# A change to a kernel

A Trainium2 kernel in Tile. Each change is traced through the code before it is run; then its result is given, and at the end why.

## The inputs

From the reference program:

~~~python
kernel_name = 'mk_perceiver_d2_seqx_r4_71cb23'
~~~

The reference program's inputs, by name, type and shape:

~~~text
x: float32 [2, 256, 256]
ctx_512: float32 [2, 4096, 128]
L0_xattn_Wq: float32 [256, 256]
L0_xattn_Wkv: float32 [512, 128]
L0_xattn_Wo: float32 [256, 256]
L0_attn_conv_w: float32 [256, 1, 4]
L0_attn_conv_b: float32 [256]
L0_attn_A: float32 [256, 16]
L0_attn_Bp_w: float32 [16, 256]
L0_attn_Bp_b: float32 [16]
L0_attn_Cp_w: float32 [16, 256]
L0_attn_Cp_b: float32 [16]
L0_attn_D: float32 [256]
L0_attn_gate_w: float32 [256, 256]
L0_attn_gate_b: float32 [256]
L0_attn_out_w: float32 [256, 256]
L0_attn_out_b: float32 [256]
L0_attn_ln_g: float32 [256]
L0_attn_ln_b: float32 [256]
L0_ffn_w_freq_real: float32 [256, 256]
L0_ffn_w_freq_imag: float32 [256, 256]
L0_ffn_bias: float32 [256]
L1_xattn_Wq: float32 [256, 256]
L1_xattn_bq: float32 [256]
L1_xattn_Wk: float32 [128, 256]
L1_xattn_bk: float32 [256]
L1_xattn_Wv: float32 [128, 256]
L1_xattn_bv: float32 [256]
L1_attn_wq: float32 [256, 256]
L1_attn_bq: float32 [256]
L1_attn_wk: float32 [256, 256]
L1_attn_bk: float32 [256]
L1_attn_wv: float32 [256, 256]
L1_attn_bv: float32 [256]
L1_attn_wo: float32 [256, 256]
L1_attn_bo: float32 [256]
L1_ffn_W1: float32 [8, 1024, 256]
L1_ffn_W2: float32 [8, 256, 1024]
L1_ffn_Wr: float32 [8, 256]
~~~

## The kernel

This version passes the check below. Parts that the changes do not touch are left out, as marked.

~~~python
import math
from contextlib import ExitStack
from itertools import chain
import concourse.bass as bass
import concourse.tile as tile
from concourse import mybir
from concourse.masks import make_identity
F32 = mybir.dt.float32
AF = mybir.ActivationFunctionType
ALU = mybir.AluOpType
AX = mybir.AxisListType
P = 128
B, NQ, D = 2, 256, 256
NT = B * NQ // P
NC, CD = 4096, 128
H, DH = 16, 16
NG = 4
VW = DH + 1
NS = 16
E, FF = 8, 1024
NF = FF // P
TOP_Q = min(NQ, max(1, int(math.log(NQ))))
TOP_E = 2
EPS = 1e-5
BOUND = 1e30
LOWEST = -3.0e38
ORDER = "".join(
# ... lines 28 to 40 left out
def perceiver(tc: tile.TileContext, d: dict, out: bass.AP):
    with ExitStack() as ctx:
        again = layers(ctx, tc, d, out, general=False)
    with tc.If(again > 0):
        with ExitStack() as ctx:
            layers(ctx, tc, d, out, general=True)
def layers(ctx: ExitStack, tc: tile.TileContext, d: dict, out: bass.AP, general: bool):
    nc = tc.nc
    pool = lambda name, bufs: tc.tile_pool(name=name, bufs=bufs)
    const = ctx.enter_context(pool("const", 1))
    acts = ctx.enter_context(pool("acts", 1))
    small = ctx.enter_context(pool("small", 4))
    big = ctx.enter_context(pool("big", 1))
    first_banks = ExitStack()
    psum = lambda name, bufs: first_banks.enter_context(
        tc.tile_pool(name=name, bufs=bufs, space=bass.MemoryType.PSUM)
    )
    pools = {"": psum("ps0", 8)}
    def bank(name):
        return pools[""].tile([P, 512], F32, tag="bank", name=name)
    def large(tag, name):
        return big.tile([P, 4096], F32, tag=tag, name=name)
    def banks(name):
        return pools["pairs"].tile([P, 2, 512], F32, tag="banks", name=name)
    ident = const.tile([P, P], F32, tag="ident", name="ident")
    make_identity(nc, ident)
    negm = const.tile([P, 2, 4, 32], F32, tag="negm", name="negm")
    nc.gpsimd.memset(negm, 0.0)
    def load(name, shape, src, eng=None):
        t = const.tile(shape, F32, tag=name, name=name)
        (eng or nc.sync).dma_start(out=t, in_=src)
        return t
    def load_w(name, eng=None):
        src = d[name]
        k, n = src.shape
        return load(name, [P, k // P, n], src.rearrange("(c p) n -> p c n", p=P), eng)
    x = const.tile([P, NT, D], F32, tag="x", name="x")
    ctxT = [large(f"ctx{b}", f"ctxT{b}") for b in range(B)]
    def load_x(b):
        nc.sync.dma_start(
            out=x[:, 2 * b : 2 * b + 2, :], in_=d["x"][b * NQ : (b + 1) * NQ].rearrange("(t p) e -> p t e", p=P)
        )
    def load_ctxT(b, c, eng):
        s = slice(c * NC // 4, (c + 1) * NC // 4)
        eng.dma_start(out=ctxT[b][:, s], in_=d["ctxT"][b, :, s])
    load_x(0)
    wk0 = load_w("l0_wk", nc.scalar)
    load_ctxT(0, 0, nc.sync)
    wq0 = const.tile([P, 2, NG * P], F32, tag="l0_wq", name="l0_wq")
# ... lines 90 to 92 left out
    for c in range(1, 4):
        load_ctxT(0, c, nc.sync)
    nc.sync.dma_start(out=wq0[:, :, P:], in_=wq_src[:, :, P:])
    load_x(1)
    one0 = const.tile([P, 1], F32, tag="one0", name="one0")
    nc.gpsimd.memset(one0, 0.0)
    for j in range(4):
        nc.gpsimd.memset(one0[32 * j : 32 * j + 1, :], 1.0)
    cols = const.tile([P, 2, d["cols"].shape[1]], F32, tag="cols", name="cols")
    wo0, bcw, gate_w, out_w, x1_wq, x1_wkT, x1_wv, a1_wq, a1_wk, a1_wv, a1_wo, wr = (
        const.tile([P, d[n].shape[0] // P, d[n].shape[1]], F32, tag=n, name=n)
# ... lines 104 to 108 left out
    bcb = const.tile([P, 2 * NS], F32, tag="l0_bcb", name="l0_bcb")
    nrow = d["rows"].shape[0]
    rows = const.tile([P, nrow, D], F32, tag="rows", name="rows")
    a1_qb = const.tile([P, NG], F32, tag="a1_qb", name="a1_qb")
    a1_kb = const.tile([P, NG], F32, tag="a1_kb", name="a1_kb")
    def late(t, *src):
        def load(behind):
            nc.gpsimd.tensor_copy(t[:, 0, :1] if len(t.shape) == 3 else t[:, :1], behind)
            for o, i in src:
                nc.gpsimd.dma_start(out=o, in_=i)
        return load
    def ctxT1(c):
        o = ctxT[1][:, c * NC // 4 : (c + 1) * NC // 4]
        return late(o, (o, d["ctxT"][1, :, c * NC // 4 : (c + 1) * NC // 4]))
    LATE = [ctxT1(c) for c in range(4)] + [
# ... lines 124 to 141 left out
        def __init__(self, engine):
            self.engine = engine
        def __getattr__(self, name):
            def call(*args, **kw):
                i = getattr(self.engine, name)(*args, **kw)
                return tc.keep_in_program_order(i) if in_order[0] else i
            return call
    te, ve, se = Engine(nc.tensor), Engine(nc.vector), Engine(nc.scalar)
    def rstd_of(mv):
        n = mv.shape[1]
        r = small.tile([P, n], F32, tag="rstd", name="rstd")
        ve.tensor_scalar_add(r, mv[:, :, 1], EPS)
        ve.reciprocal(r, r)
        yield
        se.activation(r, r, AF.Sqrt)
        yield
        return r
    def rstd_by_vector(mv):
        n = mv.shape[1]
        v = small.tile([P, n], F32, tag="rstd", name="var")
        r = small.tile([P, n], F32, tag="rstd", name="rstd")
        t = small.tile([P, n], F32, tag="rstd", name="rt")
# ... lines 164 to 167 left out
        for _ in range(4):
# ... lines 169 to 173 left out
    def normalised(src, dst, rstd_of=rstd_of):
        n = src.shape[1]
        st = small.tile([P, n, 6], F32, tag="bnst", name="bnst")
        mv = small.tile([P, n, 2], F32, tag="bnmv", name="bnmv")
        for t in range(n):
            ve.bn_stats(st[:, t, :], src[:, t, :])
            ve.bn_aggr(mv[:, t, :], st[:, t, :])
            yield
        r = yield from rstd_of(mv)
        for t in range(n):
            ve.tensor_scalar(
                dst[:, t, :], src[:, t, :], mv[:, t, 0:1], r[:, t : t + 1], ALU.subtract, ALU.mult
            )
            yield
    def turned(src, dst, ps):
        for c in range(2):
            for t in range(2):
                te.transpose(
                    ps[:, c * NQ + t * P : c * NQ + (t + 1) * P], src[:, t, c * P : (c + 1) * P], ident
                )
        yield
        se.copy(dst.rearrange("p c n -> p (c n)"), ps)
        yield
    XN = lambda b: acts.tile([P, 2, D], F32, tag=f"xn{b}", name=f"xn{b}")
    XNT = lambda b: acts.tile([P, 2, NQ], F32, tag=f"xnT{b}", name=f"xnT{b}")
    def of(b):
        return x[:, 2 * b : 2 * b + 2, :]
    def project(ps, w, cs, src):
        for c in range(2):
            te.matmul(ps, lhsT=w[:, c, cs], rhs=src[:, c, :], start=(c == 0), stop=(c == 1))
    def project_rows(ps, src, t, w):
        for c in range(2):
            te.matmul(
                ps, lhsT=src[:, c, t * P : (t + 1) * P], rhs=w[:, c, :], start=(c == 0), stop=(c == 1)
            )
    def lowest_of(m, negm):
        for qt in range(2):
            ve.tensor_scalar_mul(negm[:, qt, :, 0], m(qt), -1.0)
    def lower(q, negm, ps):
        for qt in range(2):
            te.transpose(
                ps[:, qt * P : (qt + 1) * P], negm[:, qt, :, :].rearrange("p j r -> p (j r)"), ident
            )
        yield
        ve.tensor_tensor(q, q, ps[:, :NQ], ALU.add)
        yield
    def add_rows(b, src, w, bank):
        srcT = XNT(b)
        yield from turned(src, srcT, bank("ps_tr"))
        ps = bank("ps_wo")
        for t in range(2):
            project_rows(ps[:, t * D : (t + 1) * D], srcT, t, w)
            yield
        ve.tensor_tensor(of(b), of(b), ps.rearrange("p (t e) -> p t e", t=2), ALU.add)
        yield
    NB = 2 * E - 1
    ALWAYS = E + 4
    DIRECT = 3
    STORED = ALWAYS - 2
    route = ctx.enter_context(pool("route", 1))
    above = route.tile([P, P], F32, tag="above", name="above")
    ones = route.tile([P, P], F32, tag="ones", name="ones")
    first_slot = route.tile([P, E], F32, tag="first_slot", name="first_slot")
    rank = route.tile([P, E], F32, tag="rank", name="rank")
    further = route.tile([P, E - 1], F32, tag="further", name="further")
    dram = ctx.enter_context(tc.tile_pool(name="dram", bufs=1, space=bass.MemoryType.DRAM))
    x_slots = dram.tile([NB * P, D], F32, tag="x_slots", name="x_slots")
    y_slots = dram.tile([STORED * P, D], F32, tag="y_slots", name="y_slots")
    def route_constants(zeros):
        nc.gpsimd.memset(above, 1.0)
        nc.gpsimd.affine_select(
            out=above, in_=above, pattern=[[1, P]], compare_op=ALU.is_gt, fill=0.0, base=0, channel_multiplier=-1
        )
        nc.gpsimd.memset(ones, 1.0)
        for t, step, base in ((first_slot, P, 0), (rank, -1, E), (further, 1, 0)):
            nc.gpsimd.iota(
                t, pattern=[[step, t.shape[1]]], base=base, channel_multiplier=0, allow_small_or_imprecise_dtypes=True
            )
        nc.gpsimd.memset(zeros, 0.0)
        for k in range(NB):
            nc.gpsimd.dma_start(out=x_slots[k * P : (k + 1) * P, :], in_=zeros)
    spectral = const.tile([P, 2, D], F32, tag="l0_wk", name="spectral")
    decay = const.tile([P, 2, NS], F32, tag="decay", name="decay")
    sp, U, STATE = {}, {}, {}
    def spectral_loads():
        m = large("K0", "sp").rearrange("p (i c n) -> p i c n", i=8, c=2)
        for i, name in enumerate(("wr", "wi", "cos", "sin", "ncos", "reT", "nimT")):
            sp[name] = m[:, i, :, :]
            if i < 4:
                nc.sync.dma_start(out=sp[name], in_=d["l0_" + name].rearrange("(c p) n -> p c n", p=P))
    def spectral_matrix(bank):
        def product(terms, dst, scale):
            ps = bank("ps_f")
            for i in range(2):
                for n, (l, r) in enumerate(terms):
                    for c in range(2):
                        te.matmul(
                            ps[:, i * D : (i + 1) * D], lhsT=l[:, c, i * P : (i + 1) * P], rhs=r[:, c, :],
                            start=(n == 0 and c == 0), stop=(n == len(terms) - 1 and c == 1),
                        )
                    yield
            se.mul(dst.rearrange("p i n -> p (i n)"), ps, scale)
            yield
# ... lines 277 to 283 left out
    qk_b = const.tile([P, 4], F32, tag="qk_b", name="qk_b")
    def context_maps(bank):
        ps = bank("ps_wqT")
# ... lines 287 to 294 left out
        ps = bank("ps_maps")
# ... lines 296 to 315 left out
    def state_prologue(b, bank):
# ... lines 317 to 319 left out
        xnT = XNT(b)
        yield from turned(xn, xnT, bank("ps_tr"))
        yield
        main = large("P", "states") if b else big.tile([P, 4368], F32, tag="V0", name="states")
# ... lines 324 to 353 left out
        if b == 0:
            minus = small.tile([P, 2, 2], F32, tag="minus", name="minus")
# ... lines 356 to 380 left out
        ps = bank("ps_ut")
# ... lines 382 to 397 left out
    def state_loop(b, bank, by_vector):
# ... lines 399 to 401 left out
        IN = {}
        def weighted(n):
            for t in range(2):
                se.mul(a["ub"][n % 2][:, t, :], ut[:, t, :], bcT[:, t, n : n + 1])
        def into(n):
            IN[n] = bank("ps_in")
            for t in range(2):
                for c in range(2):
                    te.transpose(
                        IN[n][:, c * NQ + t * P : c * NQ + (t + 1) * P],
                        a["ub"][n % 2][:, t, c * P : (c + 1) * P], ident,
                    )
        def scan(n):
            for c in range(2):
                ve.tensor_tensor_scan(
                    a["h"][n % 3][:, c, :], decay[:, c, n : n + 1].to_broadcast([P, NQ]),
                    IN[n][:, c * NQ : (c + 1) * NQ], 0.0, ALU.mult, ALU.add,
                )
# ... lines 420 to 435 left out
        def summed(n):
            if by_vector < 2:
                te.matmul(yps[:, :D], lhsT=ident, rhs=a["hc"][n % 2], start=(n == 0), stop=(n == NS - 1))
# ... lines 439 to 468 left out
    def state_epilogue(b, bank):
# ... lines 470 to 475 left out
        ps = bank("ps_y0")
# ... lines 477 to 490 left out
        st = small.tile([P, 2, 6], F32, tag="bnst", name="bnst")
        mv = small.tile([P, 2, 2], F32, tag="bnmv", name="bnmv")
        ps = bank("ps_z")
# ... lines 494 to 516 left out
        xnT = XNT(b)
# ... lines 518 to 520 left out
        ps = bank("ps_s")
# ... lines 522 to 527 left out
    def context_rows(b):
        nat[b] = large("K0" if b else "Q", f"nat{b}").rearrange("p (k c) -> p k c", c=CD)
        nc.sync.dma_start(out=nat[b], in_=d["ctx"][b].rearrange("(k p) c -> p k c", p=P))
    def context_scores(b, bank):
        xn = XN(b)
        yield from normalised(of(b), xn)
        xnT = XNT(b)
        yield from turned(xn, xnT, bank("ps_tr"))
        qk = XN(b)[:, 0, :]
        ps = bank("ps_qk")
# ... lines 538 to 542 left out
        qb = small.tile([P, 2], F32, tag="qb", name="qb")
        ps = bank("ps_qb")
# ... lines 545 to 554 left out
        rec = small.tile([P, 2], F32, tag="rec", name="rec")
        X1[b] = pr, rec
        exps = []
        def scores(t):
            p = pr[t]
            mp = small.tile([P, NC // 512], F32, tag="mp1", name="mp1")
            for c in range(NC // 512):
                ps = bank("ps_s1")
                s = slice(c * 512, (c + 1) * 512)
                te.matmul(ps, lhsT=qk[:, t * P : (t + 1) * P], rhs=ctxT[b][:, s], start=True, stop=True)
                yield
                ve.tensor_scalar(p[:, s], ps, 1.0, None, ALU.mult, ALU.max, accum_out=mp[:, c : c + 1])
                yield
                if c % 2 and exps:
                    exps.pop(0)()
                    yield
            m = small.tile([P, 1], F32, tag="m1", name="m1")
            ve.reduce_max(m, mp, axis=AX.X)
            ve.tensor_add(m, m, qb[:, t : t + 1])
            nb = small.tile([P, 1], F32, tag="nb", name="nb")
            ve.tensor_sub(nb, qb[:, t : t + 1], m)
            parts = small.tile([P, 4], F32, tag="rsp", name="rsp")
            for c in range(4):
                s = slice(c * NC // 4, (c + 1) * NC // 4)
                exps.append(
                    lambda s=s, c=c: se.activation(p[:, s], p[:, s], AF.Exp, bias=nb, accum_out=parts[:, c : c + 1])
                )
            return parts
# ... lines 583 to 592 left out
    def context_sums(b, bank):
        pr, rec = X1[b]
        ve.tensor_tensor(of(b), of(b), rows[:, X1_BV, :].unsqueeze(1).to_broadcast([P, 2, D]), ALU.add)
        av = bank("av1")
        waiting = None
        def weigh(k2, pT):
            for c in range(2):
                k = 2 * k2 + c
                te.matmul(
                    av[:, :NQ], lhsT=nat[b][:, k, :], rhs=pT[:, c, :], start=(k == 0), stop=(k == NC // P - 1)
                )
# ... lines 604 to 626 left out
        ps = bank("ps_o1")
# ... lines 628 to 639 left out
    def self_attention(b, bank):
        xn = XN(b)
        yield from normalised(of(b), xn)
        xnT = XNT(b)
        yield from turned(xn, xnT, bank("ps_tr"))
        exps = large("P" if b else "K1", "aexps")
        rest = big.tile([P, 4368], F32, tag="V0" if b else "V1", name="arest")
        QT = [rest[:, g * NQ : (g + 1) * NQ] for g in range(NG)]
        KT = [rest[:, (NG + g) * NQ : (NG + g + 1) * NQ] for g in range(NG)]
        sums = [rest[:, (2 * NG + g) * NQ : (2 * NG + g + 1) * NQ] for g in range(NG)]
        at = 3 * NG * NQ
# ... lines 651 to 668 left out
        ps = bank("ps_av")
# ... lines 670 to 680 left out
        def first(g, j0):
            ps = [bank("ps_am") for _ in range(2)]
            def half(qt):
                for jj in range(2):
                    r = slice(32 * (j0 + jj), 32 * (j0 + jj) + 32)
                    te.matmul(
                        ps[jj][:, qt * NQ : (qt + 1) * NQ], lhsT=QT[g][r, qt * P : (qt + 1) * P], rhs=KT[g][r, :],
                        start=True, stop=True,
                    )
            def done():
                for jj in range(2):
                    ve.reduce_max(
                        m[:, :, 4 * g + j0 + jj], ps[jj].rearrange("p (q k) -> p q k", q=2), axis=AX.X
                    )
                    yield
            return half, done
        def second(g, j0, p):
            sc = [bank("asc") for _ in range(2)]
            def half(kc):
                for jj in range(2):
                    r = slice(32 * (j0 + jj), 32 * (j0 + jj) + 32)
                    te.matmul(
                        sc[jj][:, kc * NQ : (kc + 1) * NQ], lhsT=KT[g][r, kc * P : (kc + 1) * P], rhs=QT[g][r, :],
                        start=True, stop=True,
                    )
            def done():
                for jj in range(2):
                    se.activation(p[:, j0 + jj, :], sc[jj], AF.Exp)
                    yield
            return half, done
        def weigh(g, p):
            av = bank("aav")
            for kc in range(2):
                for j in range(4):
                    te.matmul(
                        av[32 * j : 32 * j + 32, :NQ],
                        lhsT=vt[:, kc, (4 * g + j) * VW : (4 * g + j) * VW + 32],
                        rhs=p[:, j, kc * NQ : (kc + 1) * NQ],
                        start=(kc == 0),
                        stop=(kc == 1),
                    )
            yield
            ve.tensor_copy(sums[g], av[:, :NQ])
            yield
        pe = lambda g: exps[:, g % 2 * 2048 : (g % 2 + 1) * 2048].rearrange("p (j n) -> p j n", j=4)
        mask = small.tile([P, 2, H], F32, tag="mask", name="mask")
        o_all = acts.tile([P, 2, D], F32, tag=f"O{b}", name="aO")
        tail = small.tile([H, 8], F32, tag="lowest", name="lowest")
        nc.gpsimd.memset(tail, LOWEST)
        def choice():
# ... lines 731 to 738 left out
            top = small.tile([H, 8], F32, tag="top", name="top")
# ... lines 740 to 751 left out
        def chosen(g):
# ... lines 753 to 757 left out
            f = small.tile([P, 2, 4], F32, tag="af", name="af")
# ... lines 759 to 767 left out
        for n in range(NG + 3):
# ... lines 769 to 787 left out
            if one_pass:
                lowest_of(lambda qt: m[:, qt, 4 * n : 4 * n + 4], neg)
                yield
            if 0 <= n - 3:
                yield from weigh(n - 3, pe(n - 3))
            if n == NG:
                ve.tensor_tensor(of(b), of(b), rows[:, A1_BO, :].unsqueeze(1).to_broadcast([P, 2, D]), ALU.add)
                yield
            if n == NG + 1:
                yield from chosen(0)
                yield
            if n == NG + 2:
                for g in range(1, NG):
                    yield from chosen(g)
                    yield
        for _ in choosing:
            yield
        yield from add_rows(b, o_all, a1_wo, bank)
    O = [acts.tile([P, 2, D], F32, tag=f"O{b}", name=f"O{b}") for b in range(B)]
# ... lines 807 to 809 left out
    QT = [qk[:, g * NT * P : (g + 1) * NT * P] for g in range(NG)]
    KCS = [qk[:, (NG + i) * 512 : (NG + i + 1) * 512] for i in range(4)]
    head = large("V1", "head")
    if not general:
        KCS += [head[:, 2048 + i * 512 : 2048 + (i + 1) * 512] for i in range(4)]
    XNS = {}
    def normal(b):
        if b:
            xn, xnT = XN(1), XNT(0)
        else:
            xn = head[:, : 2 * D].rearrange("p (t e) -> p t e", t=2)
            xnT = head[:, 2 * D : 4 * D].rearrange("p (c n) -> p c n", c=2)
        for _ in normalised(of(b), xn, rstd_by_vector if b else rstd_of):
            yield
        ps = bank("ps_tr")
        for c in range(2):
            for t in range(2):
                te.transpose(ps[:, c * NQ + t * P : c * NQ + (t + 1) * P], xn[:, t, c * P : (c + 1) * P], ident)
        ve.tensor_copy(xnT.rearrange("p c n -> p (c n)"), ps)
        XNS[b] = xnT
    def queries(g, b):
        ps = bank("ps_q")
        project(ps[:, :NQ], wq0, slice(g * P, (g + 1) * P), XNS[b])
        ve.tensor_scalar_mul(QT[g][:, b * NQ : (b + 1) * NQ], ps[:, :NQ], DH**-0.5)
    groups = [(b, g) for b in range(B) for g in range(NG)]
    NK = NC // P
    STEPS = NK // 2
    HW = 8 * VW
    chunks = NC // 512
    SEEN = 256
    VT, KC, AV = {}, {}, {}
    KB = [large(f"K{i}", f"KB{i}") for i in range(3)]
    wkc = one.tile([P, H * DH], F32, tag="wkc", name="wkc")
    def blank(i, first=0):
        for c in range(first, NC, 1024):
            n = min(1024, NC - c)
            nc.gpsimd.tensor_copy(KB[i][:, c : c + n], one0.to_broadcast([P, n]))
    def keys(h2, c, copy):
        b, half = divmod(h2, 2)
        ps = bank("ps_k")
        te.matmul(
            ps, lhsT=wkc[:, half * P : (half + 1) * P], rhs=ctxT[b][:, c * 512 : (c + 1) * 512],
            start=True, stop=True,
        )
        KC[h2, c] = KCS[c if h2 == 0 and not general else (h2 * chunks + c) % 4]
        copy(KC[h2, c], ps)
    def place(G, c):
        kc = KC[G // 2, c]
        for j in range(4):
            at = 64 * (G % 2) + 16 * j
            nc.sync.dma_start(
                out=KB[G % 3][32 * j + 1 : 32 * j + 1 + DH, c * 512 : (c + 1) * 512], in_=kc[at : at + DH, :]
            )
    def values_of(h2, k4, copy):
        b, half = divmod(h2, 2)
        if k4 == 0:
            vt = big.tile([P, NK * HW + 16], F32, tag=f"V{half}", name="V")
            nc.gpsimd.memset(vt[:, NK * HW :], 0.0)
            nc.gpsimd.memset(vt[:, : NK * HW].rearrange("p (k r) -> p k r", r=VW)[:, :, DH], 1.0)
            VT[h2] = vt
        ps = bank("ps_v")
        for c in range(4):
            k = (4 * k4 + c) * P
            te.matmul(
                ps[:, c * P : (c + 1) * P],
                lhsT=ctxT[b][:, k : k + P],
                rhs=wv0[:, 0, half * P : (half + 1) * P],
                start=True,
                stop=True,
            )
        copy(
            VT[h2][:, 4 * k4 * HW : 4 * (k4 + 1) * HW].rearrange("p (k r) -> p k r", r=VW)[:, :, :DH],
            ps.rearrange("p (k r) -> p k r", r=DH),
        )
    def greatest(G):
        b, g = groups[G]
        m = None
        for k in range(0, NC if general else SEEN, SEEN):
            two = [banks("ps_1") for _ in range(2)]
            for qt in range(2):
                for j in range(4):
                    r = slice(32 * j, 32 * j + 32)
                    te.matmul(
                        two[j // 2][:, j % 2, qt * SEEN : (qt + 1) * SEEN],
                        lhsT=QT[g][r, (2 * b + qt) * P : (2 * b + qt + 1) * P],
                        rhs=KB[G % 3][r, k : k + SEEN],
                        start=True,
                        stop=True,
                    )
            mp = small.tile([P, 4, 2], F32, tag="mp", name="mp")
            for i in range(2):
                ve.reduce_max(
                    mp[:, 2 * i : 2 * i + 2, :], two[i].rearrange("p j (q n) -> p j q n", q=2), axis=AX.X
                )
            if m is not None:
                ve.tensor_tensor(mp, mp, m, ALU.max)
            m = mp
            yield
        lowest_of(lambda qt: m[:, :, qt], negm)
        yield
        for _ in lower(QT[g][:, b * NQ : (b + 1) * NQ], negm, bank("ps_negm")):
            pass
    def scores(n, p):
        G, kp = divmod(n, STEPS)
        b, g = groups[G]
        two = [banks("ps_2") for _ in range(2)]
        for c in range(2):
            k = (2 * kp + c) * P
            for j in range(4):
                r = slice(32 * j, 32 * j + 32)
                te.matmul(
                    two[j // 2][:, j % 2, c * NQ : (c + 1) * NQ],
                    lhsT=KB[G % 3][r, k : k + P],
                    rhs=QT[g][r, b * NQ : (b + 1) * NQ],
                    start=True,
                    stop=True,
                )
        for k in range(2):
            se.activation(p[:, 2 * k : 2 * k + 2, :], two[k], AF.Exp)
    def weigh(n, p):
        G, kp = divmod(n, STEPS)
        b, g = groups[G]
        vt = VT[2 * b + g // 2]
        if kp == 0:
            AV[G] = pools["sums"].tile([P, 512], F32, tag="av", name="av")
        for c in range(2):
            for j in range(4):
                at = (2 * kp + c) * HW + (4 * (g % 2) + j) * VW
                te.matmul(
                    AV[G][32 * j : 32 * j + 32, :NQ],
                    lhsT=vt[:, at : at + 32],
                    rhs=p[:, j, c * NQ : (c + 1) * NQ],
                    start=(kp == 0 and c == 0),
                    stop=(kp == STEPS - 1 and c == 1),
                )
        if kp == STEPS - 1:
            av = AV[G]
            AV[G] = XNT(1)[:, 0, :] if G % 2 else one.tile([P, NQ], F32, tag="av", name="av")
            ve.tensor_copy(AV[G], av[:, :NQ])
    def finished(G):
        b, g = groups[G]
        ps = bank("ps_o")
        for qt in range(2):
            te.transpose(ps[:, qt * P : (qt + 1) * P], AV[G][:, qt * P : (qt + 1) * P], ident)
        o = ps[:, : 2 * P].rearrange("p (q j r) -> p q j r", q=2, r=32)[:, :, :, :VW]
        if not general:
            two = XN(0)[:, :, : 8 * VW].rearrange("p i (q j r) -> p i q j r", q=2, r=VW)
            whole, o, same = o, two[:, 0], two[:, 1]
            ve.tensor_scalar(o, whole, BOUND, -BOUND, ALU.min, ALU.max)
            ve.tensor_tensor(same, o, whole, ALU.is_equal)
            ve.tensor_reduce(bounded[:, G : G + 1], same, axis=AX.XYZ, op=ALU.min)
        f = small.tile([P, 2, 4], F32, tag="af", name="f")
        ve.reciprocal(f, o[:, :, :, DH])
        ve.tensor_tensor(
            O[b][:, :, 4 * DH * g : 4 * DH * (g + 1)].rearrange("p q (j r) -> p q j r", r=DH),
            o[:, :, :, :DH],
            f.unsqueeze(3).to_broadcast([P, 2, 4, DH]),
            ALU.mult,
        )
    NM = STEPS * len(groups)
    exps = large("P", "exps")
    P_OF = lambda n: exps[:, n % 2 * 2048 : (n % 2 + 1) * 2048].rearrange("p (j n) -> p j n", j=4)
    bounded = const.tile([P, len(groups)], F32, tag="bounded", name="bounded")
    made = {}
    def at(n, *what):
        made.setdefault(n, []).append(what)
    def run(steps):
        for _ in steps:
            pass
    def first_keys():
        ps = bank("ps_k")
        te.matmul(ps, lhsT=wk0[:, 0, :P], rhs=ctxT[0][:, :512], start=True, stop=True)
        se.copy(
            wkc.rearrange("p (h r) -> p h r", r=DH),
            wk0[:, 0, :].rearrange("p (h r) -> p h r", r=32)[:, :, 1 : 1 + DH],
        )
        se.activation(KB[0][:, :512], ps, AF.Identity, bias=one0)
    def steady_banks():
        pools[""] = psum("ps1", 1)
        pools["pairs"] = psum("ps2", 3)
        pools["sums"] = psum("psa", 1)
    blank(0, 512)
    if general:
        first_banks.close()
        steady_banks()
# ... lines 995 to 997 left out
        first_keys()
        blank(1)
        blank(2)
        for b in range(B):
            run(normal(b))
            for g in range(NG):
                queries(g, b)
        for G in range(len(groups)):
            if G % 2 == 0:
                for c in range(chunks):
                    keys(G // 2, c, ve.tensor_copy)
                    for k in range(2):
                        if (G, c, k) != (0, 0, 0):
                            place(G + k, c)
                for k4 in range(NK // 4):
                    values_of(G // 2, k4, ve.tensor_copy)
            run(greatest(G))
            for n in range(G * STEPS, (G + 1) * STEPS):
                scores(n, P_OF(n))
# ... lines 1017 to 1019 left out
    else:
        for c in range(4, chunks):
            at(c - 4, keys, 0, c, ve.tensor_copy)
            at(c - 4, place, 0, c)
            at(c - 3, values_of, 0, c, ve.tensor_copy)
        for c in range(chunks):
            at(2 + c, place, 1, c)
        for h2 in range(1, B * 2):
            for c in range(chunks):
                n = STEPS * (2 * h2 - 1) + 2 * c
                at(n, keys, h2, c, ve.tensor_copy)
                at(n, place, 2 * h2, c)
                at(n + 1, place, 2 * h2 + 1, c)
                n += 1 if h2 == 1 else 2 - STEPS
                at(n, values_of, h2, c, ve.tensor_copy)
        for g in range(1, NG):
            at(2 * g + 4, queries, g, 0)
        at(40, lambda: run(normal(1)))
        for g in range(NG):
            at(44 + 2 * g, queries, g, 1)
        for i, f in enumerate(LATE):
            at(20 + i, lambda f=f, i=i: f(P_OF(20 + i)[:, 3, :1]))
        at(50, route_constants, O[1][:, 0, :])
        at(NM - STEPS - 4, spectral_loads)
        in_order[0] = True
        first_keys()
        keys(0, 0, se.copy)
        run(normal(0))
        keys(0, 1, se.copy)
        place(0, 1)
        values_of(0, 0, se.copy)
        blank(1)
        blank(2)
        queries(0, 0)
        values_of(0, 1, se.copy)
        first_banks.close()
        steady_banks()
        nxt = greatest(0)
        next(nxt)
        for c in (2, 3):
            keys(0, c, se.copy)
            place(0, c)
        next(nxt)
        for c in (2, 3):
            values_of(0, c, se.copy)
        run(nxt)
        for n in range(NM):
            G, i = divmod(n, STEPS)
# ... lines 1068 to 1072 left out
            if i == 3 and G:
                finished(G - 1)
            if i == 9 and G + 1 < len(groups):
                nxt = greatest(G + 1)
            if i >= 9 and G + 1 < len(groups):
                next(nxt, None)
        weigh(NM - 1, P_OF(NM - 1))
        finished(len(groups) - 1)
        in_order[0] = False
    first_banks.close()
    post = ctx.enter_context(tc.tile_pool(name="post", bufs=8, space=bass.MemoryType.PSUM))
    def bank(name):
        return post.tile([P, 512], F32, tag="s", name=name)
    HOMES = ("ctx0", "ctx1", "Q", "K0", "K2", "K1", "V1")
    weights = []
    def experts(e):
        w = large(HOMES[len(weights) % len(HOMES)], "w")
        w1 = w[:, : 2 * FF].rearrange("p (c f) -> p c f", c=2)
        w2 = w[:, 2 * FF :].rearrange("p (c o) -> p c o", c=NF)
        if isinstance(e, int):
            s1, s2 = d["moe_w1"][e], d["moe_w2"][e]
        else:
            s1 = d["moe_w1"][bass.ds(e, 1)].rearrange("o k f -> (o k) f")
            s2 = d["moe_w2"][bass.ds(e, 1)].rearrange("o k f -> (o k) f")
        nc.sync.dma_start(out=w1, in_=s1.rearrange("(c p) f -> p c f", p=P))
        nc.sync.dma_start(out=w2, in_=s2.rearrange("(c p) o -> p c o", p=P))
        weights.append((w1, w2))
    LOADED = len(HOMES)
    xn5 = const.tile([P, NT, D], F32, tag="l0_wq", name="xn5")
    count = const.tile([P, P], F32, tag="l0_wv", name="count")
    nc.gpsimd.iota(count, pattern=[[1, P]], base=1, channel_multiplier=0, allow_small_or_imprecise_dtypes=True)
    logits = const.tile([P, NT, E], F32, tag="logits", name="logits")
    def router(b, bank):
        yield from normalised(of(b), xn5[:, 2 * b : 2 * b + 2, :])
        xnT = XNT(b)
        yield from turned(xn5[:, 2 * b : 2 * b + 2, :], xnT, bank("ps_tr"))
        ps = bank("ps_r")
        for t in range(2):
            project_rows(ps[:, t * E : (t + 1) * E], xnT, t, wr)
        yield
        ve.tensor_copy(logits[:, 2 * b : 2 * b + 2, :], ps[:, : 2 * E].rearrange("p (t e) -> p t e", e=E))
        yield
    def later(*what):
        for f, *at in what:
            f(*at)
        yield
# ... lines 1119 to 1135 left out
        for _ in streams[which]:
# ... lines 1137 to 1143 left out
    with pool("ffn", 1) as one:
        gathered = large("P", "gathered")
        room = big.tile([P, 4368], F32, tag="V0", name="room")
        warm = small.tile([P, 1], F32, tag="warm", name="warm")
        nc.scalar.activation(warm, xn5[:, NT - 1, :1], AF.Exp, scale=0.0)
        picked = one.tile([P, NT + 1, E], F32, tag="picked", name="picked")
        nc.vector.memset(picked[:, NT, :], 0.0)
        def at_work(n):
            ps = bank("ps_work")
            for _ in range(n):
                te.matmul(ps[:, :D], lhsT=ident, rhs=rows[:, LN_G, :], start=True, stop=True)
# ... lines 1155 to 1157 left out
        best = one.tile([P, TOP_E, NT], F32, tag="best", name="best")
        sel = one.tile([P, TOP_E, NT, E], F32, tag="sel", name="sel")
        rest = one.tile([P, NT, E], F32, tag="rest", name="rest")
        f = one.tile([P, NT], F32, tag="fr", name="fr")
# ... lines 1162 to 1173 left out
        ps = bank("ps_n")
# ... lines 1175 to 1186 left out
        def turn_to(k, ps):
            xT[k] = room[:, 2816 + k % 3 * D : 2816 + (k % 3 + 1) * D].rearrange("p (c n) -> p c n", c=2)
            nc.vector.tensor_copy(xT[k], ps[:, : 2 * P].rearrange("p (c n) -> p c n", c=2))
        number = one.tile([P, NT, E], F32, tag="number", name="number")
        nc.vector.scalar_tensor_tensor(number, pos, 1.0, picked[:, :NT, :], ALU.add, ALU.mult)
        def direct(k):
            S = gathered[:, 2048 + k * 512 : 2048 + (k + 1) * 512].rearrange("p (t n) -> p t n", t=NT)
            for t in range(NT):
                nc.vector.tensor_single_scalar(S[:, t, :], count, number[:, t, k : k + 1], ALU.is_equal)
            ps = bank("ps_xs")
            for c in range(2):
                for t in range(NT):
                    te.matmul(
                        ps[:, c * P : (c + 1) * P], lhsT=xn5[:, t, c * P : (c + 1) * P], rhs=S[:, t, :],
                        start=(t == 0), stop=(t == NT - 1),
                    )
            turn_to(k, ps)
        direct(0)
        in_order[0] = False
        more = one.tile([P, E], F32, tag="more", name="more")
# ... lines 1207 to 1209 left out
        upto = one.tile([P, E], F32, tag="upto", name="upto")
        nc.vector.tensor_tensor_scan(upto, ones[:, :E], more, 0.0, ALU.mult, ALU.add)
        away = one.tile([P, E], F32, tag="away", name="away")
# ... lines 1213 to 1215 left out
        slot = one.tile([P, NT, E], F32, tag="slot", name="slot")
# ... lines 1217 to 1219 left out
        two = one.tile([P, TOP_E, NT, E], F32, tag="two", name="two")
        nc.vector.tensor_tensor(two, sel, slot.unsqueeze(1).to_broadcast([P, TOP_E, NT, E]), ALU.mult)
        both = one.tile([P, TOP_E, NT], F32, tag="both", name="both")
        nc.vector.reduce_sum(both, two, axis=AX.X)
        at = one.tile([P, TOP_E, NT], mybir.dt.int32, tag="at", name="at")
# ... lines 1225 to 1237 left out
        before = one.tile([P, E - 1, E], F32, tag="before", name="before")
# ... lines 1239 to 1244 left out
        who = one.tile([P, E - 1], F32, tag="who", name="who")
        nc.vector.reduce_sum(who, before, axis=AX.X)
        unbounded = const.tile([P, 1], mybir.dt.int32, tag="unbounded", name="unbounded")
        def again():
            return nc.values_load(unbounded[0:1, :], min_val=0, max_val=P + E)
        if not general:
            few = small.tile([P, 2], F32, tag="few", name="few")
# ... lines 1252 to 1257 left out
        whoi = one.tile([P, E - 1], mybir.dt.int32, tag="whoi", name="whoi")
        nc.vector.tensor_scalar_min(whoi, who, float(E - 1))
        mx = best[:, 0, :]
        pe = one.tile([P, NT, E], F32, tag="pe", name="pe")
        nc.vector.tensor_tensor(pe, lg, mx.unsqueeze(2).to_broadcast([P, NT, E]), ALU.subtract)
        nc.scalar.activation(pe, pe, AF.Exp)
        share = one.tile([P, TOP_E, NT], F32, tag="share", name="share")
# ... lines 1265 to 1267 left out
        sm = small.tile([P, NT], F32, tag="rsm", name="rsm")
        nc.vector.reduce_sum(sm, pe, axis=AX.X)
        nc.vector.reciprocal(sm, sm)
        nc.vector.tensor_mul(share, share, sm.unsqueeze(1).to_broadcast([P, TOP_E, NT]))
        rs = small.tile([P, NT], F32, tag="rs2", name="rs2")
# ... lines 1273 to 1275 left out
        known = one.tile([P, TOP_E, NT], mybir.dt.int32, tag="known", name="known")
        nc.vector.tensor_scalar_min(known, both, float(STORED * P - 1))
        kept = one.tile([P, TOP_E, NT], F32, tag="kept", name="kept")
        nc.vector.scalar_tensor_tensor(kept, both, float(STORED * P), share, ALU.is_lt, ALU.mult)
        def fetch(k):
            xs[k] = room[:, 2048 + k % 3 * D : 2048 + (k % 3 + 1) * D]
            nc.scalar.dma_start(out=xs[k], in_=x_slots[k * P : (k + 1) * P, :])
        def turn(k):
            ps = bank("ps_xs")
            for c in range(2):
                nc.tensor.transpose(ps[:, c * P : (c + 1) * P], xs[k][:, c * P : (c + 1) * P], ident)
            turn_to(k, ps)
# ... lines 1288 to 1301 left out
        Y, SHARES = {}, {}
# ... lines 1303 to 1315 left out
        def shares(k):
            m = [gathered[:, 2048 + i * 512 : 2048 + (i + 1) * 512].rearrange("p (t n) -> p t n", t=NT) for i in range(2)]
            rel = small.tile([P, TOP_E, NT], F32, tag="rel", name="rel")
# ... lines 1319 to 1330 left out
        def combine(ks):
            ps = [bank("ps_c") for _ in range(NT)]
            for k in ks:
                for t in range(NT):
                    nc.tensor.matmul(
                        ps[t][:, :D], lhsT=SHARES[k][:, t * P : (t + 1) * P], rhs=Y[k],
                        start=(k == ks[0]), stop=(k == ks[-1]),
                    )
            for t in range(NT):
                ve.tensor_tensor(x[:, t, :], x[:, t, :], ps[t][:, :D], ALU.add)
        def collect(i, t):
            row = gathered[:, (i * NT + t) * D : (i * NT + t + 1) * D]
            nc.gpsimd.indirect_dma_start(
                out=row, out_offset=None, in_=y_slots,
                in_offset=bass.IndirectOffsetOnAxis(ap=known[:, i, t : t + 1], axis=0),
            )
            def added():
                ve.scalar_tensor_tensor(x[:, t, :], row, kept[:, i, t : t + 1], x[:, t, :], ALU.mult, ALU.add)
            return added
        def expert_of(k):
            return nc.values_load(
                whoi[0:1, k - E : k - E + 1], engines=[mybir.EngineType.SP], min_val=0, max_val=E - 1
            )
        def blocks(k0, k1, behind):
            for k in range(max(k0, DIRECT), min(k0 + 4, k1)):
                fetch(k)
# ... lines 1357 to 1368 left out
        def next_weights(k):
            e = k + LOADED
            if e < ALWAYS:
                experts(e if e < E else expert_of(e))
            if k == STORED - 3:
                shares(STORED)
                shares(STORED + 1)
            if k == STORED - 1:
                rows_of.extend(collect(i, t) for i in range(TOP_E) for t in range(NT))
        def write():
            for t in range(NT):
                (nc.scalar if t % 2 else nc.sync).dma_start(out=out[t * P : (t + 1) * P, :], in_=x[:, t, :])
# ... lines 1381 to 1393 left out
        def add_up(k):
            shares(k)
            combine((k,))
        blocks(ALWAYS, NB, add_up)
        write()
def _laid_out(i):
    import numpy as np
    f = np.float32
    T = lambda a: np.ascontiguousarray(np.asarray(a).T)
    def quadrants(wT):
        w = np.asarray(wT).reshape(-1, H, DH)
        o = np.zeros((w.shape[0], H, 32), f)
        o[:, :, 1 : 1 + DH] = w
        return o.reshape(w.shape[0], H * 32)
    def quadrant_columns(v, first):
        o = np.zeros((NG, 4, 32), f)
        o[:, :, 0] = first
        o[:, :, 1 : 1 + DH] = np.asarray(v).reshape(NG, 4, DH)
        return np.ascontiguousarray(o.reshape(NG, P).T)
    one0 = np.zeros((4, 32, 1), f)
# ... lines 1414 to 1467 left out
def kernel(**inputs):
# ... lines 1469 to 1473 left out
    for name, a in _laid_out(inputs).items():
        a = np.ascontiguousarray(a)
        arrays[f"in_{name}"] = a
        aps[name] = nc.dram_tensor(f"in_{name}", a.shape, mybir.dt.from_np(a.dtype), kind="ExternalInput").ap()
    out = nc.dram_tensor("out_x", (B * NQ, D), F32, kind="ExternalOutput").ap()
# ... lines 1479 to 1483 left out
~~~

## The check

Each version is built for the chip and then run in the instruction-level simulator with its race detector on. The run must end, and the outputs must be finite and agree with the reference within bounds. A version can fail by a data race, a semaphore race, a deadlock, NaN or inf, wrong values, a read of memory that it has not written, or a refusal by the build. The simulator fills memory that was never written with NaN and refuses most reads of bytes that still belong to an earlier tile. Tile gives a tile its slot at its first write; tiles of one tag take their slots in the order in which the code first writes them, while other ready work may be reordered; a deadlock over slots is found when the kernel is built.

## Change 1, to the kernel above

~~~diff
--- before.py
+++ after.py
@@ -55,13 +55,15 @@
     psum = lambda name, bufs: first_banks.enter_context(
         tc.tile_pool(name=name, bufs=bufs, space=bass.MemoryType.PSUM)
     )
-    pools = {"": psum("ps0", 8)}
+    ps2, ps1, psa = psum("ps2", 3), psum("ps1", 1), psum("psa", 1)
     def bank(name):
-        return pools[""].tile([P, 512], F32, tag="bank", name=name)
+        return ps1.tile([P, 512], F32, tag="bank", name=name)
+    def sums_bank(name):
+        return psa.tile([P, 512], F32, tag="av", name=name)
     def large(tag, name):
         return big.tile([P, 4096], F32, tag=tag, name=name)
     def banks(name):
-        return pools["pairs"].tile([P, 2, 512], F32, tag="banks", name=name)
+        return ps2.tile([P, 2, 512], F32, tag="banks", name=name)
     ident = const.tile([P, P], F32, tag="ident", name="ident")
     make_identity(nc, ident)
     negm = const.tile([P, 2, 4, 32], F32, tag="negm", name="negm")
@@ -80,18 +82,18 @@
         nc.sync.dma_start(
             out=x[:, 2 * b : 2 * b + 2, :], in_=d["x"][b * NQ : (b + 1) * NQ].rearrange("(t p) e -> p t e", p=P)
         )
-    def load_ctxT(b, c, eng):
-        s = slice(c * NC // 4, (c + 1) * NC // 4)
+    def load_ctxT(b, s, eng):
         eng.dma_start(out=ctxT[b][:, s], in_=d["ctxT"][b, :, s])
     load_x(0)
     wk0 = load_w("l0_wk", nc.scalar)
-    load_ctxT(0, 0, nc.sync)
+    for c in range(2):
+        load_ctxT(0, slice(c * 512, (c + 1) * 512), nc.sync)
     wq0 = const.tile([P, 2, NG * P], F32, tag="l0_wq", name="l0_wq")
     wq_src = d["l0_wq"].rearrange("(c p) n -> p c n", p=P)
     nc.scalar.dma_start(out=wq0[:, :, :P], in_=wq_src[:, :, :P])
     wv0 = load_w("l0_wv", nc.scalar)
     for c in range(1, 4):
-        load_ctxT(0, c, nc.sync)
+        load_ctxT(0, slice(c * 1024, (c + 1) * 1024), nc.sync)
     nc.sync.dma_start(out=wq0[:, :, P:], in_=wq_src[:, :, P:])
     load_x(1)
     one0 = const.tile([P, 1], F32, tag="one0", name="one0")
@@ -811,7 +813,7 @@
     KCS = [qk[:, (NG + i) * 512 : (NG + i + 1) * 512] for i in range(4)]
     head = large("V1", "head")
     if not general:
-        KCS += [head[:, 2048 + i * 512 : 2048 + (i + 1) * 512] for i in range(4)]
+        KCS = [head[:, 2048 + i * 512 : 2048 + (i + 1) * 512] for i in range(4)] + KCS
     XNS = {}
     def normal(b):
         if b:
@@ -819,14 +821,16 @@
         else:
             xn = head[:, : 2 * D].rearrange("p (t e) -> p t e", t=2)
             xnT = head[:, 2 * D : 4 * D].rearrange("p (c n) -> p c n", c=2)
+        XNS[b] = xnT
         for _ in normalised(of(b), xn, rstd_by_vector if b else rstd_of):
             yield
         ps = bank("ps_tr")
         for c in range(2):
             for t in range(2):
                 te.transpose(ps[:, c * NQ + t * P : c * NQ + (t + 1) * P], xn[:, t, c * P : (c + 1) * P], ident)
+        yield
         ve.tensor_copy(xnT.rearrange("p c n -> p (c n)"), ps)
-        XNS[b] = xnT
+        yield
     def queries(g, b):
         ps = bank("ps_q")
         project(ps[:, :NQ], wq0, slice(g * P, (g + 1) * P), XNS[b])
@@ -836,7 +840,7 @@
     STEPS = NK // 2
     HW = 8 * VW
     chunks = NC // 512
-    SEEN = 256
+    SEEN = P
     VT, KC, AV = {}, {}, {}
     KB = [large(f"K{i}", f"KB{i}") for i in range(3)]
     wkc = one.tile([P, H * DH], F32, tag="wkc", name="wkc")
@@ -844,15 +848,19 @@
         for c in range(first, NC, 1024):
             n = min(1024, NC - c)
             nc.gpsimd.tensor_copy(KB[i][:, c : c + n], one0.to_broadcast([P, n]))
-    def keys(h2, c, copy):
+    def keys(h2, c, copy, n=1):
         b, half = divmod(h2, 2)
-        ps = bank("ps_k")
-        te.matmul(
-            ps, lhsT=wkc[:, half * P : (half + 1) * P], rhs=ctxT[b][:, c * 512 : (c + 1) * 512],
-            start=True, stop=True,
-        )
-        KC[h2, c] = KCS[c if h2 == 0 and not general else (h2 * chunks + c) % 4]
-        copy(KC[h2, c], ps)
+        ps = bank("ps_k") if n == 1 else banks("ps_k")
+        for i in range(n):
+            te.matmul(
+                ps if n == 1 else ps[:, i, :], lhsT=wkc[:, half * P : (half + 1) * P],
+                rhs=ctxT[b][:, (c + i) * 512 : (c + i + 1) * 512], start=True, stop=True,
+            )
+            KC[h2, c + i] = KCS[c + i if h2 == 0 and not general else -4 + (h2 * chunks + c + i) % 4]
+        if n == 1:
+            copy(KC[h2, c], ps)
+        else:
+            copy(head[:, 2048 + c * 512 : 2048 + (c + n) * 512], ps.rearrange("p i n -> p (i n)"))
     def place(G, c):
         kc = KC[G // 2, c]
         for j in range(4):
@@ -860,26 +868,27 @@
             nc.sync.dma_start(
                 out=KB[G % 3][32 * j + 1 : 32 * j + 1 + DH, c * 512 : (c + 1) * 512], in_=kc[at : at + DH, :]
             )
-    def values_of(h2, k4, copy):
+    def values_of(h2, k4, copy, n=1):
         b, half = divmod(h2, 2)
         if k4 == 0:
             vt = big.tile([P, NK * HW + 16], F32, tag=f"V{half}", name="V")
             nc.gpsimd.memset(vt[:, NK * HW :], 0.0)
             nc.gpsimd.memset(vt[:, : NK * HW].rearrange("p (k r) -> p k r", r=VW)[:, :, DH], 1.0)
             VT[h2] = vt
-        ps = bank("ps_v")
-        for c in range(4):
+        ps = bank("ps_v") if n == 1 else banks("ps_v")
+        flat = ps if n == 1 else ps.rearrange("p i n -> p (i n)")
+        for c in range(4 * n):
             k = (4 * k4 + c) * P
             te.matmul(
-                ps[:, c * P : (c + 1) * P],
+                flat[:, c * P : (c + 1) * P],
                 lhsT=ctxT[b][:, k : k + P],
                 rhs=wv0[:, 0, half * P : (half + 1) * P],
                 start=True,
                 stop=True,
             )
         copy(
-            VT[h2][:, 4 * k4 * HW : 4 * (k4 + 1) * HW].rearrange("p (k r) -> p k r", r=VW)[:, :, :DH],
-            ps.rearrange("p (k r) -> p k r", r=DH),
+            VT[h2][:, 4 * k4 * HW : 4 * (k4 + n) * HW].rearrange("p (k r) -> p k r", r=VW)[:, :, :DH],
+            flat.rearrange("p (k r) -> p k r", r=DH),
         )
     def greatest(G):
         b, g = groups[G]
@@ -899,7 +908,8 @@
             mp = small.tile([P, 4, 2], F32, tag="mp", name="mp")
             for i in range(2):
                 ve.reduce_max(
-                    mp[:, 2 * i : 2 * i + 2, :], two[i].rearrange("p j (q n) -> p j q n", q=2), axis=AX.X
+                    mp[:, 2 * i : 2 * i + 2, :],
+                    two[i][:, :, : 2 * SEEN].rearrange("p j (q n) -> p j q n", q=2), axis=AX.X,
                 )
             if m is not None:
                 ve.tensor_tensor(mp, mp, m, ALU.max)
@@ -908,7 +918,7 @@
         lowest_of(lambda qt: m[:, :, qt], negm)
         yield
         for _ in lower(QT[g][:, b * NQ : (b + 1) * NQ], negm, bank("ps_negm")):
-            pass
+            yield
     def scores(n, p):
         G, kp = divmod(n, STEPS)
         b, g = groups[G]
@@ -931,7 +941,7 @@
         b, g = groups[G]
         vt = VT[2 * b + g // 2]
         if kp == 0:
-            AV[G] = pools["sums"].tile([P, 512], F32, tag="av", name="av")
+            AV[G] = sums_bank("av")
         for c in range(2):
             for j in range(4):
                 at = (2 * kp + c) * HW + (4 * (g % 2) + j) * VW
@@ -976,25 +986,24 @@
     def run(steps):
         for _ in steps:
             pass
-    def first_keys():
-        ps = bank("ps_k")
-        te.matmul(ps, lhsT=wk0[:, 0, :P], rhs=ctxT[0][:, :512], start=True, stop=True)
+    def compact_keys():
         se.copy(
             wkc.rearrange("p (h r) -> p h r", r=DH),
             wk0[:, 0, :].rearrange("p (h r) -> p h r", r=32)[:, :, 1 : 1 + DH],
         )
-        se.activation(KB[0][:, :512], ps, AF.Identity, bias=one0)
-    def steady_banks():
-        pools[""] = psum("ps1", 1)
-        pools["pairs"] = psum("ps2", 3)
-        pools["sums"] = psum("psa", 1)
-    blank(0, 512)
+    def first_keys():
+        ps = banks("ps_k")
+        for c in range(2):
+            te.matmul(
+                ps[:, c, :], lhsT=wk0[:, 0, :P], rhs=ctxT[0][:, c * 512 : (c + 1) * 512], start=True, stop=True
+            )
+        se.activation(KB[0][:, :1024], ps.rearrange("p c n -> p (c n)"), AF.Identity, bias=one0)
+    blank(0, 1024)
     if general:
-        first_banks.close()
-        steady_banks()
         for f in LATE:
             f(x[:, 0, :1])
         route_constants(O[1][:, 0, :])
+        compact_keys()
         first_keys()
         blank(1)
         blank(2)
@@ -1007,7 +1016,7 @@
                 for c in range(chunks):
                     keys(G // 2, c, ve.tensor_copy)
                     for k in range(2):
-                        if (G, c, k) != (0, 0, 0):
+                        if G + k or c > 1:
                             place(G + k, c)
                 for k4 in range(NK // 4):
                     values_of(G // 2, k4, ve.tensor_copy)
@@ -1019,9 +1028,9 @@
         spectral_loads()
     else:
         for c in range(4, chunks):
-            at(c - 4, keys, 0, c, ve.tensor_copy)
-            at(c - 4, place, 0, c)
-            at(c - 3, values_of, 0, c, ve.tensor_copy)
+            at(2 * c - 8, keys, 0, c, ve.tensor_copy)
+            at(2 * c - 8, place, 0, c)
+            at(2 * c - 7, values_of, 0, c, ve.tensor_copy)
         for c in range(chunks):
             at(2 + c, place, 1, c)
         for h2 in range(1, B * 2):
@@ -1032,37 +1041,39 @@
                 at(n + 1, place, 2 * h2 + 1, c)
                 n += 1 if h2 == 1 else 2 - STEPS
                 at(n, values_of, h2, c, ve.tensor_copy)
-        for g in range(1, NG):
-            at(2 * g + 4, queries, g, 0)
-        at(40, lambda: run(normal(1)))
-        for g in range(NG):
-            at(44 + 2 * g, queries, g, 1)
         for i, f in enumerate(LATE):
             at(20 + i, lambda f=f, i=i: f(P_OF(20 + i)[:, 3, :1]))
         at(50, route_constants, O[1][:, 0, :])
         at(NM - STEPS - 4, spectral_loads)
+        behind = {8 * g - 2: lambda g=g: queries(g, 0) for g in range(1, NG)}
+        behind.update({2 * g + 45: lambda g=g: queries(g, 1) for g in range(NG)})
         in_order[0] = True
+        nc.scalar.activation(bounded[:, :1], one0, AF.Sqrt)
+        ps = sums_bank("ps_warm")
+        for _ in range(8):
+            te.matmul(ps[:, :P], lhsT=ident, rhs=ident, start=True, stop=True)
+        compact_keys()
+        nxt = normal(0)
+        for _ in range(4):
+            next(nxt)
         first_keys()
-        keys(0, 0, se.copy)
-        run(normal(0))
-        keys(0, 1, se.copy)
-        place(0, 1)
-        values_of(0, 0, se.copy)
+        values_of(0, 0, se.copy, 2)
+        for _ in range(3):
+            next(nxt)
+        nc.gpsimd.tensor_copy(KB[1][:, :1], head[:, :1])
         blank(1)
         blank(2)
+        keys(0, 2, se.copy, 2)
+        for c in (2, 3):
+            place(0, c)
+        run(nxt)
         queries(0, 0)
-        values_of(0, 1, se.copy)
-        first_banks.close()
-        steady_banks()
+        keys(0, 0, se.copy, 2)
         nxt = greatest(0)
         next(nxt)
-        for c in (2, 3):
-            keys(0, c, se.copy)
-            place(0, c)
-        next(nxt)
-        for c in (2, 3):
-            values_of(0, c, se.copy)
+        values_of(0, 2, se.copy, 2)
         run(nxt)
+        other = normal(1)
         for n in range(NM):
             G, i = divmod(n, STEPS)
             scores(n, P_OF(n))
@@ -1070,6 +1081,10 @@
                 f(*what)
             if n:
                 weigh(n - 1, P_OF(n - 1))
+            if n in behind:
+                behind[n]()
+            if n >= 20:
+                next(other, None)
             if i == 3 and G:
                 finished(G - 1)
             if i == 9 and G + 1 < len(groups):
~~~

### Trace

1. The hunks in order.
- PSUM pools: `ps0` (8 banks) goes; `ps2` (3×2 banks), `ps1` (1), `psa` (1) live from the start.
- `load_ctxT` takes a slice; the first quarter loads as two 512-column DMAs.
- `KCS`: the four `head` slices move in front of the four `qk` slices.
- `normal`: `XNS[b]` is set early; two yields added.
- `SEEN` 256 → 128; `reduce_max` reads `[:, :, : 2 * SEEN]`.
- `keys`, `values_of`: option `n=2` over a bank pair; new `KCS` index.
- `greatest` yields inside `lower`; `weigh` uses `sums_bank`.
- `compact_keys` split off; `first_keys` fills `KB[0][:, :1024]`; `blank(0, 1024)`; the general skip rule changes.
- Schedule of chunks 4 to 7, `behind`, `other`, warm-up instructions, reordered prologue, a GpSimd copy into `KB[1]`.

2. PSUM space and loads. 6 + 1 + 1 = 8 banks of 2 KiB, the full 16 KiB per partition; `first_banks.close()` still precedes `post`. Each paired matmul writes 512 or 128 columns inside one bank. Loads cover 0:512, 512:1024, then 1024:4096 in three, so `ctxT[0]` is whole.

3. `KCS` indices. Non-general list: 0 to 3 are `head[:, 2048:4096]`, 4 to 7 are `qk` slices. For h2=0, `keys(0, 2, …, 2)` copies to `head[:, 3072:4096]` = `KCS[2]`, `KCS[3]`; `keys(0, 0, …, 2)` to `head[:, 2048:3072]` = `KCS[0]`, `KCS[1]`. For h2≥1 the index −4…−1 selects the `qk` slices, and in the general list of four it selects 0…3. Does `keys(1, c)` overwrite `KCS[4..7]` early? It starts at n=16; the last reader, `place(1, 7)`, is at n=9, so it does not.

4. Coverage of `KB[0]`. `first_keys` writes columns 0:1024 on all partitions, `blank(0, 1024)` the rest, `place(0, 2)`, `place(0, 3)` in the prologue. Chunk c≥4 is placed at n = 0, 2, 4, 6; `scores(n)` reads columns 256n:256n+256, so chunk c is first read at n=2c = 8…14. Values for k4=c are made at n = 1, 3, 5, 7 and first read by `weigh(2c)`. `place(1, c)` at n=2+c needs `KC[0, c]`: c=4 made at 0, used at 6; c=7 made at 6, used at 9. All come after their writers. In the general path `G + k or c > 1` skips only (0, c=0 and 1, k=0), exactly what `first_keys` wrote.

5. Does the one-slot `ps1` cycle in the prologue? `normal(0)` yields: two `bn` trips (1, 2), `rstd_of` (3, 4), two `tensor_scalar` (5, 6), the transposes (7), the copy (8). After 4+3 `next` calls `ps_tr` is written and not yet read. Between there and `run(nxt)` only `keys(0, 2, se.copy, 2)` takes PSUM, from `banks`. `queries(0, 0)` takes `bank` after the copy. In `greatest(0)`, `bank("ps_negm")` is written in `lower`, after `values_of(0, 2, …, 2)`, which uses a pair. The pairs: `first_keys`, values, keys, keys, `two`, then values again; each is read by an instruction that the code places before the write needing its slot. No cycle here.

6. Tag `V1`. `head` holds it until its last reader: `queries(3, 0)` through `XNS[0]`, now at `behind[22]`. The next `V1` tile is `values_of(1, 0)` at n = 16+1 = 17: its GpSimd memsets and its VectorE copy wait for `head` to be released. The passing code ran `queries(3, 0)` at n = 2·3+4 = 10, before 17. Now `behind` keys are 8g−2 = 6, 14, 22. This needs following.

7. The wait chain. `values_of(1, 0)` at n=17 allocates `vt = big.tile(..., tag=f"V{half}")` with half=1, in `big` with one buffer. Its first write needs `head`'s slot. It then takes `bank("ps_v")`, the single `ps1` slot, writes it by four matmuls, and its only reader is `copy(VT[h2][...], flat...)`, which writes `vt`. So `ps_v` is released only after `vt` has a slot. `queries(3, 0)` at n=22 does `ps = bank("ps_q")` and `project(ps[:, :NQ], wq0, ..., XNS[b])`, with `XNS[0] = head[:, 512:1024]`. Tiles of tag `bank` are first written in code order, so `ps_q` follows `ps_v` (n=17) and needs its slot. The cycle: `ps_q` waits for release of `ps_v`; that waits for the copy into `vt`; that waits for `head`'s release; that waits for the matmuls into `ps_q`, which read `head`.

8. Test of the numbers. STEPS = 32/2 = 16. For h2=1, c=0: `n = 16*(2*1-1) + 0 = 16`, then `n += 1` gives 17, and `at(17, values_of, 1, 0, ...)`. `divmod(1, 2)` = (0, 1), tag `V1`, the tag of `head = large("V1", "head")`. The printed context of the last hunk shows `f(*what)` running in the loop ahead of `behind[n]()`. `normal(0)` takes the `else` branch, so `xnT` lies in `head`. Can reordering help? No: `ps_v` and `ps_q` share one tag with one buffer and the order of first writes is fixed; `in_order[0]` is also true, which puts the n=17 VectorE copy ahead of the n=22 `tensor_scalar_mul`. `queries(2, 0)` at n=14 is before 17 and harmless; only g=3 closes the cycle. Could `head` and `vt` hold slots together? The tag has `bufs` 1, so not. This is a slot deadlock, independent of timing.

9. Remaining places, briefly.
- `greatest` now yields four times (loop, `lowest_of`, two in `lower`), driven at i = 9…12. `ps_negm` is written at i=11 and read at i=12. For G=0 (n=11, 12) nothing takes `bank` between. For G=1, i=11 is n=27; at n=28 `keys(1, 6)` takes `bank("ps_k")` before `next(nxt)` issues the add that reads `ps_negm`. Its matmul waits for that add, while its VectorE copy stands ahead of the add in program order: a second cycle, met later than n=17 to 22.
- `other = normal(1)` from n=20: its yield count depends on `rstd_by_vector`, partly left out; `ps_tr` is likewise held over a step there, not resolved.
- `bounded[:, :1]` gets sqrt of `one0` (0 or 1), finite, overwritten by `finished(0)`.
- `ps_warm` has no reader; matmuls of `ident` into PSUM are legal, and its slot precedes `AV[0]`.
- The copy `KB[1][:, :1]` from `head[:, :1]` is SBUF to SBUF, after yields 5 and 6 wrote `xn`; `blank(1)` overwrites it.
- `SEEN` 128: matmuls write columns 0:256 and the reduce reads the same 256. A maximum over fewer keys is a looser shift, guarded by `bounded`.

10. Weighing. The cycle over `V1` and `ps1` of steps 7 and 8 rests on printed lines and holds on every schedule; it begins at n=17. The `ps_negm` cycle at n=28 is the same class and ranks second. No illegal operand or space overflow appears ahead of them. The forecast is a deadlock found when the kernel is built.

Verdict before the run: it deadlocks (chance of passing: 4 in 100).

### Result

The version deadlocked.

~~~text
DeadlockException: Deadlock detected!
Tile V_1293 (needed by I-1294, InstMemset from kernel.py::875) is waiting for a slot of tag 'V0' of pool 'big' (bufs=1); all of that tag's slots are held by V_179.
Tile sp_3258 (needed by I-3259, InstDMACopy from kernel.py::265) is waiting for a slot of tag 'K0' of pool 'big' (bufs=1); all of that tag's slots are held by KB0_145.
Tile w_5720 (needed by I-5721, InstDMACopy from kernel.py::1112) is waiting for a slot of tag 'ctx0' of pool 'big' (bufs=1); all of that tag's slots are held by ctxT0_84.
Tile V_727 (needed by I-728, InstMemset from kernel.py::875) is waiting for a slot of tag 'V1' of pool 'big' (bufs=1); all of that tag's slots are held by head_144.
Tile nat0_4480 (needed by I-4481, InstDMACopy from kernel.py::532) is waiting for a slot of tag 'Q' of pool 'big' (bufs=1); all of that tag's slots are held by qk_143.
Tile count_3692 (needed by I-3693, InstIota from kernel.py::1118) is waiting for a slot of tag 'l0_wv' of pool 'const' (bufs=1); all of that tag's slots are held by l0_wv_93.
Tile ps_k_757 (needed by I-758, InstMatmult from kernel.py::148) is waiting for a slot of tag 'bank' of pool 'ps1' (bufs=1); all of that tag's slots are held by ps_v_730.
If the tiles on a line above must be live at the same time, raise bufs= for their tag or give some of them another tag.
  line 1494, in kernel: with tile.TileContext(nc) as tc:
~~~

## Trying a fix

Steps 7 and 8 found it: V_727 waits for `head_144`, ps_k_757 for ps_v_730, and `queries(3, 0)` comes too late at n=22. It must precede n=17. Step 9's held `ps_negm`, and likewise `ps_tr` of `normal(1)`, must be read within their own loop step.

~~~diff
--- before.py
+++ after.py
@@ -829,5 +829,6 @@
             for t in range(2):
                 te.transpose(ps[:, c * NQ + t * P : c * NQ + (t + 1) * P], xn[:, t, c * P : (c + 1) * P], ident)
-        yield
+        if not b:
+            yield
         ve.tensor_copy(xnT.rearrange("p c n -> p (c n)"), ps)
         yield
@@ -919,5 +920,5 @@
         yield
         for _ in lower(QT[g][:, b * NQ : (b + 1) * NQ], negm, bank("ps_negm")):
-            yield
+            pass
     def scores(n, p):
         G, kp = divmod(n, STEPS)
@@ -1046,5 +1047,5 @@
         at(50, route_constants, O[1][:, 0, :])
         at(NM - STEPS - 4, spectral_loads)
-        behind = {8 * g - 2: lambda g=g: queries(g, 0) for g in range(1, NG)}
+        behind = {4 * g + 2: lambda g=g: queries(g, 0) for g in range(1, NG)}
         behind.update({2 * g + 45: lambda g=g: queries(g, 1) for g in range(NG)})
         in_order[0] = True
~~~

Queries for b=0 now run at n=6, 10 and 14, so `head` has its last reader before `values_of(1, 0)` at n=17. Every `bank` tile of the loop is written and read within one step, and the prologue keeps its count of `next` calls. No space is added. The yield count of `rstd_by_vector` is partly left out; `normal(1)` must end before n=45. The narrower `SEEN` is a smaller numerical risk. Chance of passing: 85 in 100.

The patched version passed the check.

The pass confirms that the three hunks together cure the cycle; the patched version was not run on a chip. The `ps_negm` and `ps_tr` hunks were not tested alone, and whether the `ps_tr` one was needed depends on left-out lines of `rstd_by_vector`. "must be read within their own loop step" is too strong: the read has only to come, in code order, before the next `bank` tile, as it does over n=11 and 12. Given up are the change's yields inside `lower` and before the copy of `normal(1)`, and its steps 14 and 22 for `queries(2, 0)` and `queries(3, 0)`.

## Why change 1 failed

A one-slot tag passes on only after its holder's last use, so that use may not wait, by any route, on work that needs the slot; here the route runs through the one-slot tag `bank`. The rule comes from the message and the code. Before the change `2 * g + 4` ran `queries(3, 0)` at step 10, and `lower` and `normal(1)` each ran whole within a step, so no `bank` tile stayed unread across the loop's other work.

On a chip. The build stops while the instructions are being ordered, so no program exists and nothing reaches a chip.

The trace in hindsight. Steps 6 to 8 decided it, and they hold: 17 against 22, with two one-slot tags. Step 7 shortened the chain: the message names `ps_k_757` as the waiter behind `ps_v_730`, and `ps_q` stands further back in the same queue. The step 9 cycle at n=28 recounts correctly, but the message does not report it. The step 9 doubt on `ps_tr` in `normal(1)` rested on the partly left-out `rstd_by_vector`; the patched version drops that yield for b=1, so no run settles it. "Guarded by `bounded`" also rested partly on left-out lines.

To carry over. When a change moves the last reader of a tile in a one-slot tag later, compare its new step with the step of that tag's next first write, and check whether the reader waits on work behind that write, through another tag whose slots are all held or through an engine's program order.
